# A change to a kernel

A Trainium2 kernel in raw Bass. Each change is traced through the code before it is run; then its result is given, and at the end why.

## The inputs

From the reference program:

~~~python
kernel_name = 'mk_decoder_postln_d1_seqx_r4_be1f2b'
~~~

The reference program's inputs, by name, type and shape:

~~~text
x: float32 [16, 128, 256]
ctx_1024: float32 [16, 128, 256]
L0_attn_Wq: float32 [256, 256]
L0_attn_bq: float32 [256]
L0_attn_Wk: float32 [256, 256]
L0_attn_bk: float32 [256]
L0_attn_Wv: float32 [256, 256]
L0_attn_bv: float32 [256]
L0_attn_Wo: float32 [256, 256]
L0_attn_bo: float32 [256]
L0_attn_ln_g: float32 [256]
L0_attn_ln_b: float32 [256]
L0_xattn_Wq: float32 [256, 256]
L0_xattn_bq: float32 [256]
L0_xattn_Wk: float32 [256, 256]
L0_xattn_bk: float32 [256]
L0_xattn_Wv: float32 [256, 256]
L0_xattn_bv: float32 [256]
L0_xattn_Wo: float32 [256, 256]
L0_xattn_bo: float32 [256]
L0_ffn_wg1: float32 [256, 64]
L0_ffn_bg1: float32 [64]
L0_ffn_wg2: float32 [64, 8]
L0_ffn_w_in: float32 [8, 256, 512]
L0_ffn_w_out: float32 [8, 512, 256]
~~~

## The kernel

This version passes the check below. Parts that the changes do not touch are left out, as marked.

~~~python
from contextlib import ExitStack
import numpy as np
import concourse.bass as bass
from concourse import mybir
f32 = mybir.dt.float32
f16 = mybir.dt.float16
bf16 = mybir.dt.bfloat16
ACT = mybir.ActivationFunctionType
ALU = mybir.AluOpType
AX = mybir.AxisListType
NB, S, D = 16, 128, 256
NH, DH = 16, 16
NE, HID, G = 8, 512, 64
P = 128
KC = D // P
HC = HID // P
WSCALE = 256.0
PSCALE = 64.0
EPS = 1e-5
GT = 4
HALVES = 2
TW = HALVES * P
MAXT = (2 * NB * S + NE * (TW - 1)) // TW
TR = 4
MAXI = -(-MAXT // TR)
MAXC = MAXI * TR * HALVES
SPARE = TW
MAGIC = 1.5 * 2 ** 23
CQV, CK, CO, CQ2, CK2, CV2, CO2 = 0, 512, 768, 1024, 1280, 1536, 1792
NPW = 2048
RQV, RO, RV2, RO2, NROW = 0, 512, 768, 1024, 1280
VK, VK2, VQ2, VG, VB, NVEC = 0, 2, 4, 6, 8, 10
def decoder_layer(nc, x, ctx, wpack, rows, vecs, wg1, bg1, wg2, w_in, w_out, out):
    x2d = nc.dram_tensor("x2d", (NB * S + SPARE, D), f32).ap()
    tokens = nc.dram_tensor("tokens", (NB * S + SPARE, D), f32).ap()
    es = ExitStack()
    with es:
        def sb(name, shape, dt=f32):
            return es.enter_context(nc.sbuf_tensor(name, shape, dt))
        def pair(name, shape, dt=f32):
            return [sb(f"{name}{i}", shape, dt) for i in range(2)]
        def sem(name):
            return es.enter_context(nc.semaphore(name))
# ... lines 44 to 48 left out
        neghalf = sb("neghalf", [P, NB])
# ... lines 50 to 57 left out
        X = pair("X", [P, D])
        C = pair("C", [P, D])
        XTh = pair("XTh", [P, KC, P], f16)
        XTl = pair("XTl", [P, KC, P], f16)
        QV = pair("QV", [P, 2 * D])
        qmax = pair("qmax", [P, NH])
        QS = pair("QS", [P, D])
        QE = pair("QE", [P, D])
        kmax = pair("kmax", [P, KC])
        knb = pair("knb", [P, KC])
        KE = pair("KE", [P, KC, P])
        ksum = pair("ksum", [P, KC])
        krec = pair("krec", [P, KC])
        QKT = pair("QKT", [P, 2 * KC, P])
        ST = pair("ST", [P, KC, P + 8])
        qrec = pair("qrec", [P, NH])
        ON = pair("ON", [P, D])
        OL = pair("OL", [P, D])
        OTh = pair("OTh", [P, KC, P], f16)
        OTl = pair("OTl", [P, KC, P], f16)
        XB = pair("XB", [P, D])
# ... lines 79 to 93 left out
        EW = sb("EW", [P, NE, 2, 2048], f16)
# ... lines 95 to 99 left out
        NM = pair("NM", [P, 2, 64], bf16)
        MT = pair("MT", [P, P], bf16)
        EX = pair("EX", [P, 4, P])
# ... lines 103 to 109 left out
        X2 = pair("X2", [P, D])
        rows_all = sb("rows_all", [P, NB, D])
        X2Th = pair("X2Th", [P, KC, P], f16)
        X2Tl = pair("X2Tl", [P, KC, P], f16)
        x_v = x.rearrange("(i p) s d -> i p s d", p=2)
        ctx_v = ctx.rearrange("(i p) s d -> i p s d", p=2)
        rows_v = rows_all[:].rearrange("q (i p) d -> q i p d", p=2)
        tokens_v = tokens[0:NB * S].rearrange("(i p s) d -> i p s d", p=2, s=S)
        x2d_v = x2d[0:NB * S].rearrange("(i p s) d -> i p s d", p=2, s=S)
        wg1_f = sb("wg1_f", [P, KC, G])
        wg1h = sb("wg1h", [P, KC, G], f16)
        wg1l = sb("wg1l", [P, KC, G], f16)
# ... lines 122 to 124 left out
        GG = scratch[0:G, 0:NB * P]
        GG_v = GG.rearrange("g (i p t) -> g i p t", p=2, t=P)
        L = sb("L", [P, NB, NE])
        lmax = sb("lmax", [P, NB])
        LE = sb("LE", [P, NB, NE])
        lsum = sb("lsum", [P, NB])
        lrec = sb("lrec", [P, NB])
        PR = sb("PR", [P, NB, NE])
        lower = sb("lower", [P, NE, NE])
        number = sb("number", [P, NB], mybir.dt.int32)
        number_f = sb("number_f", [P, NB])
        along_i = sb("along_i", [P, P], mybir.dt.int32)
        along = sb("along", [P, P])
        spare_i = sb("spare_i", [P, MAXI * TR, HALVES], mybir.dt.int32)
        spare_f = sb("spare_f", [P, MAXC])
        down8 = sb("down8", [P, NE])
        down8_i = sb("down8_i", [P, NE], mybir.dt.int32)
        before = sb("before", [P, P], f16)
        ones = sb("ones", [P, P], f16)
        blank = sb("blank", [P, HALVES, D])
        top = sb("top", [P, 2, NB])
        rest = sb("rest", [P, NB, NE])
        score = sb("score", [P, NB, NE])
# ... lines 148 to 151 left out
        over = sb("over", [P, NE, NB])
# ... lines 153 to 156 left out
        SL = sb("SL", [P, NB, NE])
        spick = sb("spick", [P, 2, NB, NE])
        slot_f = sb("slot_f", [P, 2, NB])
        column = sb("column", [P, 2, NB])
        place_in = sb("place_in", [P, 2, NB])
        odd_col = sb("odd_col", [P, 2, NB])
        shift = sb("shift", [P, 2, NB])
        table = sb("table", [P, MAXC])
        home = sb("home", [P, MAXC], mybir.dt.int32)
        gate = sb("gate", [P, MAXC])
        passed = sb("passed", [P, MAXI * TR, NE])
        texp_f = sb("texp_f", [P, MAXI * TR])
        texp = sb("texp", [P, MAXI * TR], mybir.dt.int32)
        EW_v = EW[:].rearrange("q e l (p n) -> q e l p n", p=2)
        EWF = [scratch[:, 2048 + 1024 * p:3072 + 1024 * p] for p in range(2)]
        TX = [sb(f"TX{k}", [P, HALVES, D]) for k in range(TR)]
        TXh = [t[:].bitcast(f16).rearrange("p (c t) -> p c t", c=KC) for t in (QS[0], QS[1])]
        TXl = [t[:].bitcast(f16).rearrange("p (c t) -> p c t", c=KC) for t in (XB[0], XB[1])]
        HF = [scratch[:, 1024 * k:1024 * k + 1024].rearrange("p (h t) -> p h t", h=HC) for k in range(2)]
        HH = [t[:].bitcast(f16).rearrange("p (h t) -> p h t", h=HC) for t in QV]
        HL = [t[:].rearrange("p j t -> p (j t)").bitcast(f16).rearrange("p (h t) -> p h t", h=HC) for t in EX]
        Y = [t[:].rearrange("p c t -> p (c t)").rearrange("p (f d) -> p f d", f=HALVES) for t in QKT]
        HOT = [t[:].rearrange("p k n -> p (k n)").bitcast(f32).rearrange("p (b t) -> p b t", b=NB) for t in (wh, wl)]
        COLS = rows_all[:].rearrange("p b d -> p (b d)")[:, 0:2 * NB * 2 * MAXC]\
            .rearrange("p (k b v c) -> p k b v c", k=2, b=NB, v=2)
        HOTC = scratch[:, 0:2 * NB * MAXC].rearrange("p (k b c) -> p k b c", k=2, b=NB)
        from_rows = [sb(f"from_rows{k}", [P, HALVES], mybir.dt.int32) for k in range(TR)]
        to_rows = [sb(f"to_rows{k}", [P, HALVES], mybir.dt.int32) for k in range(TR)]
        home_v = home[:].rearrange("q (i k f) -> q i k f", k=TR, f=HALVES)
        gate_v = gate[:].rearrange("q (i k f) -> q i k f", k=TR, f=HALVES)
        texp_v = texp[0:1, :].rearrange("q (i k) -> q i k", k=TR)
        fst = sb("fst", [P, NB, 6])
        fmv = sb("fmv", [P, NB, 2])
        fnm = sb("fnm", [P, NB])
        fve = sb("fve", [P, NB])
        frs = sb("frs", [P, NB])
        bank = [es.enter_context(nc.psum_tensor(f"bank{i}", [P, 512], f32)) for i in range(8)]
        def chunks(t, n, w=P):
            return t[:, 0:n * w].rearrange("p (c w) -> p c w", c=n)
        s_w_ld = [sem(f"s_w_ld{q}") for q in range(4)]
        s_rows_ld, s_vec_ld, s_g_ld = sem("s_rows_ld"), sem("s_vec_ld"), sem("s_g_ld")
        s_cst, s_cstb = sem("s_cst"), sem("s_cstb")
# ... lines 199 to 227 left out
        s_x2st = [sem(f"s_x2st{p}") for p in range(2)]
        s_gg, s_l_ps, s_lsb = sem("s_gg"), sem("s_l_ps"), sem("s_lsb")
        s_gh, s_gcp = sem("s_gh"), sem("s_gcp")
        s_ewld = [sem(f"s_ewld{q}") for q in range(2)]
        s_tok = [sem(f"s_tok{q}") for q in range(2)]
        s_cnt_sel = sem("s_cnt_sel")
        s_spare, s_cnt_ps, s_slot = sem("s_spare"), sem("s_cnt_ps"), sem("s_slot")
        s_from, s_to = sem("s_from"), sem("s_to")
        s_hot, s_cols, s_tab_ps, s_table = sem("s_hot"), sem("s_cols"), sem("s_tab_ps"), sem("s_table")
        s_tld = [[sem(f"s_tld{k}{f}") for f in range(HALVES)] for k in range(TR)]
        s_tT, s_tTh, s_tTl = sem("s_tT"), sem("s_tTh"), sem("s_tTl")
        s_y, s_texp = sem("s_y"), sem("s_texp")
        s_yld4 = [sem(f"s_yld{g}") for g in range(NB // GT)]
        s_blank = sem("s_blank")
        s_ewh, s_ewl, s_up, s_hf = sem("s_ewh"), sem("s_ewl"), sem("s_up"), sem("s_hf")
        s_hh, s_hl, s_dn, s_accs = sem("s_hh"), sem("s_hl"), sem("s_dn"), [sem(f"s_acc{f}") for f in range(HALVES)]
        s_acc0, s_acc1 = s_accs
        s_fbs, s_fmv, s_fve, s_frs = sem("s_fbs"), sem("s_fmv"), sem("s_fve"), sem("s_frs")
        s_fy, s_outs = sem("s_fy"), sem("s_outs")
        SC_BANK, NAT_BANK = (6, 0, 1, 5), (4, 5, 3, 7)
        def past(row, back):
            return not isinstance(row, int) or row >= back
        def split3(pe, dst, a_h, a_l, b_h, b_l, n=KC):
            for c in range(n):
                for i, (a, b) in enumerate(((a_h, b_h), (a_h, b_l), (a_l, b_h))):
                    last = pe.matmul(dst, a(c), b(c), start=(c == 0 and i == 0), stop=(c == n - 1 and i == 2))
            return last
        def within(t):
            return not isinstance(t, int) or t < MAXT
        def upto(n):
            return min(n, NB) if isinstance(n, int) else n
        def pipeline(eng, order, emit):
            steps = [(word[:-2], int(word[-1])) for word in order.split()]
            def iteration(half, odd, live):
                for step, lag in steps:
                    if lag in live:
                        at = odd - lag
                        emit(step, 2 * half + at, at % 2, half + at // 2)
            def peeled(i):
                iteration(i // 2, i % 2, [lag for lag in range(5) if 0 <= i - lag < NB])
            for i in range(6):
                peeled(i)
            with eng.Fori(3, NB // 2) as half:
                for odd in range(2):
                    iteration(half, odd, range(5))
            for i in range(NB, NB + 4):
                peeled(i)
        block = es.enter_context(nc.Block())
        @block.sync
        def _(sp):
            sp.dma_start(vec[:], vecs).then_inc(s_vec_ld, 16)
            for q in range(4):
                sp.dma_start(stage[:, :, 512 * q:512 * q + 512], wpack[:, :, 512 * q:512 * q + 512])\
                  .then_inc(s_w_ld[q], 16)
                if q == 0:
                    sp.dma_start(rowb[:], rows.partition_broadcast(P)).then_inc(s_rows_ld, 16)
            sp.dma_start(wg1_f[:], wg1).then_inc(s_g_ld, 16)
            sp.dma_start(bg1_c[:], bg1).then_inc(s_g_ld, 16)
            sp.dma_start(wg2_f[:], wg2).then_inc(s_g_ld, 16)
            sp.wait_ge(s_blank, 2)
            for dst in (x2d, tokens):
                sp.dma_start(dst[NB * S:NB * S + SPARE, :].rearrange("(f s) d -> s f d", f=HALVES), blank[:])\
                  .then_inc(s_spare, 16)
            def expert_part(e, p, piece):
                if piece >= 2:
                    sp.wait_ge(s_ewl, piece - 1)
                sp.dma_start(EWF[p].rearrange("p (k n) -> p k n", k=(KC, HC)[p]), (w_in, w_out)[p][e])\
                  .then_inc(s_ewld[p], 16)
            def emit(step, b, p, half):
                if step == "load":
                    if past(b, 2):
                        sp.wait_ge(s_xb, b - 1)
                    if past(b, 2):
                        sp.wait_ge(s_xT, b - 1)
                    sp.dma_start(X[p][:], x_v[half, p]).then_inc(s_xld[p], 16)
                    if past(b, 2):
                        sp.wait_ge(s_cT, b - 1)
                    sp.dma_start(C[p][:], ctx_v[half, p]).then_inc(s_cld[p], 16)
                if step == "weights" and isinstance(b, int) and b in (2, 3):
                    sp.wait_ge(s_wsp_l, 4 * KC + 1)
                    expert_part(0, p, p)
                if step == "weights" and not isinstance(b, int):
                    sp.wait_ge(s_ewl, b - 5)
                    sp.dma_start(EWF[p].rearrange("p (k n) -> p k n", k=(KC, HC)[p]), (w_in, w_out)[p][half - 2])\
                      .then_inc(s_ewld[p], 16)
                if step == "keep":
                    sp.wait_ge(s_x2, b + 1)
                    sp.dma_start(tokens_v[half, p], X2[p][:]).then_inc(s_tok[p], 16)
                    sp.dma_start(x2d_v[half, p], X2[p][:]).then_inc(s_x2st[p], 16)
            pipeline(sp, "load/0 weights/0 keep/3", emit)
            for piece in range(12, 2 * NE):
                expert_part(piece // 2, piece % 2, piece)
            sp.wait_ge(s_acc0, 16 * MAXT)
            sp.wait_ge(s_acc1, 16 * MAXT)
            for g in range(NB // GT):
                sp.dma_start(rows_all[:, GT * g:GT * g + GT, :],
                             tokens[0:NB * S].rearrange("(b s) d -> s b d", s=S)[:, GT * g:GT * g + GT, :])\
                  .then_inc(s_yld4[g], 16)
            for g in range(NB // GT):
                sp.wait_ge(s_fy, GT * (g + 1))
                sp.dma_start(out.rearrange("b p d -> p b d")[:, GT * g:GT * g + GT, :],
                             rows_all[:, GT * g:GT * g + GT, :]).then_inc(s_outs, 16)
            sp.wait_ge(s_outs, 16 * (NB // GT))
        @block.gpsimd
        def _(pool):
            pool.memset(ident[:], 0.0).then_inc(s_cst, 1)
            pool.memset(identb[:], 0.0).then_inc(s_cst, 1)
            pool.memset(blockmask[:], 1.0).then_inc(s_cst, 1)
            pool.memset(pick[:], 0.0).then_inc(s_cst, 1)
            pool.memset(lower[:], 1.0).then_inc(s_cst, 1)
            pool.memset(neghalf[:], -0.5).then_inc(s_cst, 1)
            for p in range(2):
                pool.memset(NM[p][:], 0.0).then_inc(s_cst, 1)
                pool.memset(V2[p][:], 1.0).then_inc(s_cst, 1)
            pool.memset(before[:], 1.0).then_inc(s_cst, 1)
            pool.memset(ones[:], 1.0).then_inc(s_cst, 1)
            pool.memset(selh[:], 0.0).then_inc(s_blank, 1)
            pool.memset(blank[:], 0.0).then_inc(s_blank, 1)
            pool.iota(number[:], [[P, NB]], base=0, channel_multiplier=1).then_inc(s_cst, 1)
            pool.iota(along_i[:], [[1, P]], base=0, channel_multiplier=0).then_inc(s_cst, 1)
            pool.iota(spare_i[:], [[0, MAXI * TR], [P, HALVES]], base=NB * S, channel_multiplier=1).then_inc(s_cst, 1)
            pool.iota(down8_i[:], [[-1, NE]], base=NE, channel_multiplier=0).then_inc(s_cst, 1)
            pool.wait_ge(s_cst, 16)
            for t in (ident, identb):
                pool.affine_select(out=t[:], in_=t[:], compare_op=ALU.not_equal, fill=1.0, base=0,
                                   pattern=[[-1, P]], channel_multiplier=1).then_inc(s_cstb, 1)
            bm = blockmask[:].rearrange("p (g d) -> p g d", g=8)
            pool.affine_select(out=bm, in_=bm, compare_op=ALU.is_ge, fill=0.0, base=0,
                               pattern=[[-DH, 8], [0, DH]], channel_multiplier=1).then_inc(s_cstb, 1)
            pool.wait_ge(s_cstb, 3)
            pool.affine_select(out=bm, in_=bm, compare_op=ALU.is_ge, fill=0.0, base=DH - 1,
                               pattern=[[DH, 8], [0, DH]], channel_multiplier=-1).then_inc(s_cstb, 1)
            for q in range(2):
                pool.affine_select(out=pick[:], in_=pick[:], compare_op=ALU.not_equal, fill=1.0, base=-64 * q,
                                   pattern=[[-1, 8], [0, P]], channel_multiplier=1).then_inc(s_cstb, 1)
                pool.wait_ge(s_cstb, 5 + q)
            pool.affine_select(out=before[:], in_=before[:], compare_op=ALU.is_ge, fill=0.0, base=-1,
                               pattern=[[1, P]], channel_multiplier=-1).then_inc(s_cstb, 1)
            pool.affine_select(out=lower[:], in_=lower[:], compare_op=ALU.is_ge, fill=0.0, base=-1,
                               pattern=[[1, NE], [-1, NE]], channel_multiplier=0).then_inc(s_cstb, 1)
            def norm(n, p, b, src, dst, signal):
                pool.wait_ge(s_ve[n], b + 1)
                pool.tensor_tensor(rstd[n][p][:], veps[n][p][:], neghalf[:, 0:1], ALU.pow).then_inc(s_rs[n], 1)
                pool.wait_ge(s_cstb, 8)
                pool.wait_ge(s_nm[n], b + 1)
                pool.wait_ge(s_rs[n], b + 1)
                pool.tensor_scalar(dst, src, nmu[n][p][:], rstd[n][p][:], ALU.add, ALU.mult).then_inc(signal, 1)
            def emit(step, b, p, half):
# ... lines 376 to 410 left out
                if step == "norm2":
                    if past(b, 2):
                        pool.wait_ge(s_x2T, b - 1)
                    if past(b, 2):
                        pool.wait_ge(s_x2st[p], 8 * b - 8 * p)
                    if past(b, 2):
                        pool.wait_ge(s_tok[p], 8 * b - 8 * p)
                    norm(2, p, b, R2[p][:], X2[p][:], s_x2)
            pipeline(pool, "xb/0 exl3/2 qs/0 norm0/0 exl0/1 norm2/3 exl1/1 norm1/0 x1b/0 exl2/1", emit)
            def gather(i, k):
                if past(i, 1):
                    pool.wait_ge(s_tT, TR * (i - 1) + k + 1)
                pool.tensor_copy(from_rows[k][:], home_v[:, i, k, :]).then_inc(s_from, 1)
                pool.wait_ge(s_from, TR * i + k + 1)
                for f in range(HALVES):
                    pool.nop(nofuse=True)
                    pool.indirect_dma_start(TX[k][:, f, :], None, x2d,
                                            bass.IndirectOffsetOnAxis(ap=from_rows[k][:, f:f + 1], axis=0))\
                        .then_inc(s_tld[k][f], 16)
            def add_up(i, k):
                t = TR * i + k
                pool.wait_ge(s_y, 2 * t + 2)
                if past(t, 1):
                    pool.wait_ge(s_acc0, 16 * t)
                if past(t, 1):
                    pool.wait_ge(s_acc1, 16 * t)
                pool.tensor_copy(to_rows[k % 2][:], home_v[:, i, k, :]).then_inc(s_to, 1)
                pool.wait_ge(s_to, t + 1)
                for f in range(HALVES):
                    pool.nop(nofuse=True)
                    pool.indirect_dma_start(tokens, bass.IndirectOffsetOnAxis(ap=to_rows[k % 2][:, f:f + 1], axis=0),
                                            Y[k % 2][:, f, :], None, compute_op=ALU.add).then_inc(s_accs[f], 16)
            pool.wait_ge(s_spare, 32)
            for p in range(2):
                pool.wait_ge(s_x2st[p], 8 * NB)
                pool.wait_ge(s_tok[p], 8 * NB)
            pool.wait_ge(s_table, 2)
            for k in range(TR):
                gather(0, k)
            def tiles(i):
                for k in range(TR):
                    gather(i + 1, k)
                    add_up(i, k)
            tiles(0)
            with pool.Fori(1, MAXI - 2) as i:
                tiles(i)
            for i in range(MAXI - 2, MAXI):
                for k in range(TR):
                    if TR * (i + 1) + k < MAXT:
                        gather(i + 1, k)
                    if TR * i + k < MAXT:
                        add_up(i, k)
            for g in range(NB // GT):
                pool.wait_ge(s_fve, g + 1)
                pool.tensor_tensor(frs[:, GT * g:GT * g + GT], fve[:, GT * g:GT * g + GT],
                                   neghalf[:, 0:GT], ALU.pow).then_inc(s_frs, 1)
        @block.scalar
        def _(act):
            for q in range(4):
# ... lines 470 to 472 left out
                act.activation(wh[:, :, 512 * q:512 * q + 512], stage[:, :, 512 * q:512 * q + 512],
                               ACT.Copy, scale=PSCALE).then_inc(s_wsp_h, 1)
            def gate_hidden(g):
                act.wait_ge(s_gcp, 4 * g + 4)
                act.activation(GG[:, 512 * g:512 * g + 512], GG[:, 512 * g:512 * g + 512], ACT.Gelu,
                               bias=bg1_c[:], scale=1.0 / WSCALE).then_inc(s_gg, 1)
            def copy(dst, src, signal):
                act.activation(dst, src, ACT.Copy).then_inc(signal, 1)
            def emit(step, b, p, half):
                if step == "XTh":
                    act.wait_ge(s_xT, b + 1)
# ... lines 484 to 585 left out
            for piece in range(10, 2 * NE):
                e, p = piece // 2, piece % 2
                act.wait_ge(s_ewld[p], 16 * e + 16)
                act.activation(EW_v[:, e, 0, p, :], EWF[p], ACT.Copy, scale=WSCALE).then_inc(s_ewh, 1)
            def tile_high(t, k):
                act.wait_ge(s_tT, t + 1)
                if past(t, 2):
                    act.wait_ge(s_up, t - 1)
                copy(TXh[k % 2][:], bank[6 + k % 2][:, :].rearrange("p (c t) -> p c t", c=KC), s_tTh)
            def hidden(t, k):
                act.wait_ge(s_up, t + 1)
                if past(t, 2):
                    act.wait_ge(s_hl, 2 * (t - 1))
                for g in range(2):
                    act.activation(HF[k % 2][:, 2 * g:2 * g + 2, :],
                                   bank[2 * (k % 2) + g][:, :].rearrange("p (h t) -> p h t", h=2),
                                   ACT.Gelu, scale=1.0 / WSCALE).then_inc(s_hf, 1)
            def gated(i, k):
                t = TR * i + k
                act.wait_ge(s_dn, t + 1)
                if past(t, 2):
                    act.wait_ge(s_acc0, 16 * (t - 1))
                if past(t, 2):
                    act.wait_ge(s_acc1, 16 * (t - 1))
                for f in range(HALVES):
                    act.activation(Y[k % 2][:, f, :], bank[4 + k % 2][:, f * D:(f + 1) * D], ACT.Copy,
                                   scale=gate_v[:, i, k, f:f + 1]).then_inc(s_y, 1)
            act.wait_ge(s_table, 2)
            tile_high(0, 0)
            tile_high(1, 1)
            hidden(0, 0)
            def tiles(i, n=TR):
                for k in range(n):
                    if within(TR * i + k + 2):
                        tile_high(TR * i + k + 2, k + 2)
                    if within(TR * i + k + 1):
                        hidden(TR * i + k + 1, k + 1)
                    gated(i, k)
            tiles(0)
            with act.Fori(1, MAXI - 1) as i:
                tiles(i)
            tiles(MAXI - 1, MAXT - TR * (MAXI - 1))
        @block.vector
        def _(dve):
            chain = [0]
            def small(op):
                chain[0] += 1
                op.then_inc(s_prep, 1)
                dve.wait_ge(s_prep, chain[0])
# ... lines 635 to 638 left out
            def weights_low(q):
                dve.wait_ge(s_wsp_h, q + 1)
                cols = slice(512 * q, 512 * q + 512)
                for c in range(KC):
                    dve.scalar_tensor_tensor(wl[:, c, cols], stage[:, c, cols], PSCALE, wh[:, c, cols],
                                             ALU.mult, ALU.subtract).then_inc(s_wsp_l, 1)
            weights_low(0)
            dve.wait_ge(s_bo_ps, 1)
# ... lines 647 to 649 left out
            for c in range(KC):
                dve.tensor_scalar(stage[:, c, CO:CO + D], stage[:, c, CO:CO + D], vec[:, VG + c:VG + c + 1],
                                  None, ALU.mult).then_inc(s_wo_fold, 1)
            dve.wait_ge(s_cstb, 8)
            small(dve.tensor_tensor(mask4[:], blockmask[:, 0:P // 2:DH], blockmask[:, P // 2:P:DH], ALU.add))
            for p in range(2):
                for c in range(KC):
                    small(dve.tensor_copy(ST[p][:, c, P:P + 8], blockmask[:, 0:P:DH]))
            small(dve.tensor_copy(number_f[:], number[:]))
            small(dve.tensor_copy(along[:], along_i[:]))
            small(dve.tensor_copy(spare_f[:], spare_i[:].rearrange("p t f -> p (t f)")))
            small(dve.tensor_copy(down8[:], down8_i[:]))
            small(dve.tensor_scalar(bq2s[:], vec[:, VQ2:VQ2 + KC], PSCALE, None, ALU.mult))
            small(dve.tensor_scalar(bk2s[:], vec[:, VK2:VK2 + KC], PSCALE, None, ALU.mult))
# ... lines 664 to 667 left out
            dve.scalar_tensor_tensor(wg1l[:], wg1_f[:], WSCALE, wg1h[:], ALU.mult, ALU.subtract)\
               .then_inc(s_wsp_l, 1)
            def low(dst, src, high, high_done, signal, row):
                dve.wait_ge(high_done, row + 1)
                dve.tensor_tensor(dst, src, high, ALU.subtract).then_inc(signal, 1)
            def stats(n, p, b, src, ready, parts=1):
                dve.wait_ge(ready, parts * b + parts)
                dve.bn_stats(bst[n][p][:], src).then_inc(s_bs[n], 1)
                dve.wait_ge(s_cstb, 8)
                dve.wait_ge(s_bs[n], b + 1)
                dve.bn_aggr(mv[n][p][:], bst[n][p][:]).then_inc(s_mv[n], 1)
                dve.wait_ge(s_mv[n], b + 1)
                if past(b, 2):
                    dve.wait_ge((s_ln0, s_x1, s_x2)[n], b - 1)
                dve.tensor_scalar(veps[n][p][:], mv[n][p][:, 1:2], EPS, None, ALU.add).then_inc(s_ve[n], 1)
                dve.tensor_scalar(nmu[n][p][:], mv[n][p][:, 0:1], -1.0, None, ALU.mult).then_inc(s_nm[n], 1)
# ... lines 684 to 853 left out
            small(dve.tensor_scalar(column[:], column[:], MAGIC, None, ALU.add))
            small(dve.tensor_scalar(column[:], column[:], MAGIC, None, ALU.subtract))
            dve.scalar_tensor_tensor(place_in[:], column[:], -float(P), slot_f[:], ALU.mult, ALU.add).then_inc(s_slot, 1)
            small(dve.tensor_scalar(odd_col[:], column[:], 0.5, -0.25, ALU.mult, ALU.add))
            small(dve.tensor_scalar(odd_col[:], odd_col[:], MAGIC, None, ALU.add))
            small(dve.tensor_scalar(odd_col[:], odd_col[:], MAGIC, None, ALU.subtract))
            small(dve.scalar_tensor_tensor(odd_col[:], odd_col[:], -2.0, column[:], ALU.mult, ALU.add))
            dve.wait_ge(s_slot, 1)
            small(dve.scalar_tensor_tensor(shift[:], odd_col[:], -float(P), place_in[:], ALU.mult, ALU.subtract))
            small(dve.scalar_tensor_tensor(shift[:], shift[:], -float(NB * S),
                                           number_f[:].unsqueeze(1).to_broadcast([P, 2, NB]), ALU.add, ALU.add))
            small(dve.tensor_scalar(top[:], top[:], 1.0 / WSCALE, None, ALU.mult))
            dve.wait_ge(s_ao2, NB)
            dve.wait_ge(s_gg, 4)
# ... lines 868 to 896 left out
            def tile_low(t, k):
                dve.wait_ge(s_tTh, t + 1)
                if past(t, 2):
                    dve.wait_ge(s_up, t - 1)
                dve.tensor_tensor(TXl[k % 2][:], bank[6 + k % 2][:, :].rearrange("p (c t) -> p c t", c=KC),
                                  TXh[k % 2][:], ALU.subtract).then_inc(s_tTl, 1)
            def split_hidden(t, k):
                for g in range(2):
                    part = slice(2 * g, 2 * g + 2)
                    dve.wait_ge(s_cstb, 8)
                    dve.wait_ge(s_hf, 2 * t + g + 1)
                    if past(t, 2):
                        dve.wait_ge(s_dn, t - 1)
                    dve.tensor_copy(HH[k % 2][:, part, :], HF[k % 2][:, part, :]).then_inc(s_hh, 1)
                    dve.wait_ge(s_hh, 2 * t + g + 1)
                    dve.tensor_tensor(HL[k % 2][:, part, :], HF[k % 2][:, part, :], HH[k % 2][:, part, :], ALU.subtract)\
                       .then_inc(s_hl, 1)
            tile_low(0, 0)
            tile_low(1, 1)
            split_hidden(0, 0)
            def tiles(i, n=TR):
                for k in range(n):
                    if within(TR * i + k + 2):
                        tile_low(TR * i + k + 2, k + 2)
                    if within(TR * i + k + 1):
                        split_hidden(TR * i + k + 1, k + 1)
            tiles(0)
            with dve.Fori(1, MAXI - 1) as i:
                tiles(i)
            tiles(MAXI - 1, MAXT - TR * (MAXI - 1))
            for g in range(NB // GT):
                rows4 = range(GT * g, GT * g + GT)
                for b in rows4:
                    if b % GT == 0:
                        dve.wait_ge(s_yld4[g], 16)
                    dve.bn_stats(fst[:, b, :], rows_all[:, b, :]).then_inc(s_fbs, 1)
                for b in rows4:
                    dve.wait_ge(s_fbs, b + 1)
                    dve.bn_aggr(fmv[:, b, :], fst[:, b, :]).then_inc(s_fmv, 1)
                dve.wait_ge(s_fmv, GT * (g + 1))
                dve.tensor_scalar(fve[:, GT * g:GT * g + GT], fmv[:, GT * g:GT * g + GT, 1], EPS, None, ALU.add)\
                   .then_inc(s_fve, 1)
            for b in range(NB):
                if b % GT == 0:
                    dve.wait_ge(s_frs, b // GT + 1)
                dve.tensor_scalar(rows_all[:, b, :], rows_all[:, b, :], fmv[:, b, 0:1], frs[:, b:b + 1],
                                  ALU.subtract, ALU.mult).then_inc(s_fy, 1)
        @block.tensor
        def _(pe):
            pe.wait_ge(s_w_ld[1], 16)
# ... lines 947 to 953 left out
            def w(t, col, width):
                return lambda c: t[:, c, col:col + width]
            def feature_major(dst, col, th, tl, signal):
                for f in range(KC):
                    last = split3(pe, dst[:, f * P:(f + 1) * P],
                                  w(wh, col + f * P, P), w(wl, col + f * P, P),
                                  lambda c: th[:, c, :], lambda c: tl[:, c, :])
                last.then_inc(signal, 1)
            def token_major(dst, col, width, th, tl, signal):
                split3(pe, dst, lambda c: th[:, c, :], lambda c: tl[:, c, :],
                       w(wh, col, width), w(wl, col, width)).then_inc(signal, 1)
            def turn(dst, src, n, signal):
                for c in range(n):
                    last = pe.transpose(dst[:, c * P:(c + 1) * P], src(c), ident[:])
                last.then_inc(signal, 1)
            def gate_logits(g):
                pe.wait_ge(s_exh, 4 * NB)
                pe.wait_ge(s_gg, g + 1)
                for b in range(4 * g, 4 * g + 4):
                    last = pe.matmul(bank[0][:, b * NE:(b + 1) * NE], GG[:, b * P:(b + 1) * P], wg2_f[:],
                                     start=True, stop=True)
                last.then_inc(s_l_ps, 1)
# ... lines 976 to 1141 left out
            def tile_turn(i, k):
                t = TR * i + k
                for f in range(HALVES):
                    pe.wait_ge(s_tld[k][f], 16 * i + 16)
                if past(t, 2):
                    pe.wait_ge(s_tTl, t - 1)
                for f in range(HALVES):
                    for c in range(KC):
                        last = pe.transpose(bank[6 + k % 2][:, c * TW + f * P:c * TW + (f + 1) * P],
                                            TX[k][:, f, c * P:(c + 1) * P], ident[:])
                last.then_inc(s_tT, 1)
            def expert_of(i, k):
                return pe.value_load(texp_v[:, i + k // TR, k % TR:k % TR + 1], min_val=0, max_val=NE - 1)
            def up(t, k, e):
                pe.wait_ge(s_tTl, t + 1)
                if past(t, 2):
                    pe.wait_ge(s_hf, 2 * (t - 1))
                wi_h, wi_l = (EW_v[:, e, lo, 0, :].rearrange("p (k h) -> p k h", k=KC) for lo in range(2))
                for h in range(HC):
                    last = split3(pe, bank[2 * (k % 2) + h // 2][:, h % 2 * TW:(h % 2 + 1) * TW],
                                  lambda c: wi_h[:, c, h * P:(h + 1) * P], lambda c: wi_l[:, c, h * P:(h + 1) * P],
                                  lambda c: TXh[k % 2][:, c, :], lambda c: TXl[k % 2][:, c, :])
                last.then_inc(s_up, 1)
# ... lines 1165 to 1186 left out
            def tiles(i, n=TR):
                e, e_next = expert_of(i, 0), expert_of(i, 1)
                for k in range(n):
                    if within(TR * i + k + 2):
                        tile_turn(i + (k + 2) // TR, (k + 2) % TR)
                    if within(TR * i + k + 1):
                        up(TR * i + k + 1, k + 1, e_next)
                    e, e_next = e_next, down(TR * i + k, k, e, (i, k + 2) if k + 1 < n else None)
# ... lines 1195 to 1198 left out
def kernel(**inputs):
# ... lines 1200 to 1202 left out
    def chunked(m):
        return m.reshape(-1, P, m.shape[-1]).transpose(1, 0, 2)
    order = ["attn_Wq", "attn_Wv", "attn_Wk", "attn_Wo", "xattn_Wq", "xattn_Wk", "xattn_Wv", "xattn_Wo"]
# ... lines 1206 to 1223 left out
    args = [nc.dram_tensor(k, v.shape, mybir.dt.from_np(v.dtype), kind="ExternalInput").ap()
            for k, v in arrays.items()]
    out = nc.dram_tensor("out", (NB, S, D), f32, kind="ExternalOutput").ap()
# ... lines 1227 to 1230 left out
~~~

## The check

Each version is built for the chip and then run in the instruction-level simulator with its race detector on. The run must end, and the outputs must be finite and agree with the reference within bounds. A version can fail by a data race, a semaphore race, a deadlock, NaN or inf, wrong values, a read of memory that it has not written, or a refusal by the build. The simulator fills memory that was never written with NaN and refuses most reads of bytes that still belong to an earlier tile.

## Change 1, to the kernel above

~~~diff
--- before.py
+++ after.py
@@ -31,8 +31,8 @@
 RQV, RO, RV2, RO2, NROW = 0, 512, 768, 1024, 1280
 VK, VK2, VQ2, VG, VB, NVEC = 0, 2, 4, 6, 8, 10
 def decoder_layer(nc, x, ctx, wpack, rows, vecs, wg1, bg1, wg2, w_in, w_out, out):
-    x2d = nc.dram_tensor("x2d", (NB * S + SPARE, D), f32).ap()
-    tokens = nc.dram_tensor("tokens", (NB * S + SPARE, D), f32).ap()
+    x2d = nc.dram_tensor("x2d", (2 * NB * S + SPARE, D), f32).ap()
+    parts = nc.dram_tensor("parts", (2 * NB * S + SPARE, D), f32).ap()
     es = ExitStack()
     with es:
         def sb(name, shape, dt=f32):
@@ -114,8 +114,7 @@
         x_v = x.rearrange("(i p) s d -> i p s d", p=2)
         ctx_v = ctx.rearrange("(i p) s d -> i p s d", p=2)
         rows_v = rows_all[:].rearrange("q (i p) d -> q i p d", p=2)
-        tokens_v = tokens[0:NB * S].rearrange("(i p s) d -> i p s d", p=2, s=S)
-        x2d_v = x2d[0:NB * S].rearrange("(i p s) d -> i p s d", p=2, s=S)
+        x2d_v = [x2d[k * NB * S:(k + 1) * NB * S].rearrange("(i p s) d -> i p s d", p=2, s=S) for k in range(2)]
         wg1_f = sb("wg1_f", [P, KC, G])
         wg1h = sb("wg1h", [P, KC, G], f16)
         wg1l = sb("wg1l", [P, KC, G], f16)
@@ -131,8 +130,8 @@
         lrec = sb("lrec", [P, NB])
         PR = sb("PR", [P, NB, NE])
         lower = sb("lower", [P, NE, NE])
-        number = sb("number", [P, NB], mybir.dt.int32)
-        number_f = sb("number_f", [P, NB])
+        number = sb("number", [P, 2, NB], mybir.dt.int32)
+        number_f = sb("number_f", [P, 2, NB])
         along_i = sb("along_i", [P, P], mybir.dt.int32)
         along = sb("along", [P, P])
         spare_i = sb("spare_i", [P, MAXI * TR, HALVES], mybir.dt.int32)
@@ -168,6 +167,8 @@
         texp_f = sb("texp_f", [P, MAXI * TR])
         texp = sb("texp", [P, MAXI * TR], mybir.dt.int32)
         EW_v = EW[:].rearrange("q e l (p n) -> q e l p n", p=2)
+        PT = [EW[:, 2 * k:2 * k + 2, :, :].rearrange("q e l n -> q (e l n)").bitcast(f32)
+              .rearrange("q (b d) -> q b d", b=NB) for k in range(2)]
         EWF = [scratch[:, 2048 + 1024 * p:3072 + 1024 * p] for p in range(2)]
         TX = [sb(f"TX{k}", [P, HALVES, D]) for k in range(TR)]
         TXh = [t[:].bitcast(f16).rearrange("p (c t) -> p c t", c=KC) for t in (QS[0], QS[1])]
@@ -180,9 +181,6 @@
         COLS = rows_all[:].rearrange("p b d -> p (b d)")[:, 0:2 * NB * 2 * MAXC]\
             .rearrange("p (k b v c) -> p k b v c", k=2, b=NB, v=2)
         HOTC = scratch[:, 0:2 * NB * MAXC].rearrange("p (k b c) -> p k b c", k=2, b=NB)
-        from_rows = [sb(f"from_rows{k}", [P, HALVES], mybir.dt.int32) for k in range(TR)]
-        to_rows = [sb(f"to_rows{k}", [P, HALVES], mybir.dt.int32) for k in range(TR)]
-        home_v = home[:].rearrange("q (i k f) -> q i k f", k=TR, f=HALVES)
         gate_v = gate[:].rearrange("q (i k f) -> q i k f", k=TR, f=HALVES)
         texp_v = texp[0:1, :].rearrange("q (i k) -> q i k", k=TR)
         fst = sb("fst", [P, NB, 6])
@@ -229,21 +227,21 @@
         s_gg, s_l_ps, s_lsb = sem("s_gg"), sem("s_l_ps"), sem("s_lsb")
         s_gh, s_gcp = sem("s_gh"), sem("s_gcp")
         s_ewld = [sem(f"s_ewld{q}") for q in range(2)]
-        s_tok = [sem(f"s_tok{q}") for q in range(2)]
         s_cnt_sel = sem("s_cnt_sel")
         s_spare, s_cnt_ps, s_slot = sem("s_spare"), sem("s_cnt_ps"), sem("s_slot")
-        s_from, s_to = sem("s_from"), sem("s_to")
+        s_x2ld = sem("s_x2ld")
         s_hot, s_cols, s_tab_ps, s_table = sem("s_hot"), sem("s_cols"), sem("s_tab_ps"), sem("s_table")
         s_tld = [[sem(f"s_tld{k}{f}") for f in range(HALVES)] for k in range(TR)]
         s_tT, s_tTh, s_tTl = sem("s_tT"), sem("s_tTh"), sem("s_tTl")
         s_y, s_texp = sem("s_y"), sem("s_texp")
-        s_yld4 = [sem(f"s_yld{g}") for g in range(NB // GT)]
+        s_yld = [sem(f"s_yld{g}") for g in range(NB // GT)]
         s_blank = sem("s_blank")
         s_ewh, s_ewl, s_up, s_hf = sem("s_ewh"), sem("s_ewl"), sem("s_up"), sem("s_hf")
-        s_hh, s_hl, s_dn, s_accs = sem("s_hh"), sem("s_hl"), sem("s_dn"), [sem(f"s_acc{f}") for f in range(HALVES)]
-        s_acc0, s_acc1 = s_accs
-        s_fbs, s_fmv, s_fve, s_frs = sem("s_fbs"), sem("s_fmv"), sem("s_fve"), sem("s_frs")
+        s_hh, s_hl, s_dn = sem("s_hh"), sem("s_hl"), sem("s_dn")
+        s_put = [[sem(f"s_put{k}{f}") for f in range(HALVES)] for k in range(2)]
+        s_fst, s_fve, s_frs = sem("s_fst"), sem("s_fve"), sem("s_frs")
         s_fy, s_outs = sem("s_fy"), sem("s_outs")
+        s_fs0, s_fnm = sem("s_fs0"), sem("s_fnm")
         SC_BANK, NAT_BANK = (6, 0, 1, 5), (4, 5, 3, 7)
         def past(row, back):
             return not isinstance(row, int) or row >= back
@@ -285,9 +283,8 @@
             sp.dma_start(bg1_c[:], bg1).then_inc(s_g_ld, 16)
             sp.dma_start(wg2_f[:], wg2).then_inc(s_g_ld, 16)
             sp.wait_ge(s_blank, 2)
-            for dst in (x2d, tokens):
-                sp.dma_start(dst[NB * S:NB * S + SPARE, :].rearrange("(f s) d -> s f d", f=HALVES), blank[:])\
-                  .then_inc(s_spare, 16)
+            sp.dma_start(x2d[2 * NB * S:2 * NB * S + SPARE, :].rearrange("(f s) d -> s f d", f=HALVES), blank[:])\
+              .then_inc(s_spare, 16)
             def expert_part(e, p, piece):
                 if piece >= 2:
                     sp.wait_ge(s_ewl, piece - 1)
@@ -312,17 +309,26 @@
                       .then_inc(s_ewld[p], 16)
                 if step == "keep":
                     sp.wait_ge(s_x2, b + 1)
-                    sp.dma_start(tokens_v[half, p], X2[p][:]).then_inc(s_tok[p], 16)
-                    sp.dma_start(x2d_v[half, p], X2[p][:]).then_inc(s_x2st[p], 16)
+                    sp.dma_start(x2d_v[0][half, p], X2[p][:]).then_inc(s_x2st[p], 16)
+                    sp.dma_start(x2d_v[1][half, p], X2[p][:]).then_inc(s_x2st[p], 16)
             pipeline(sp, "load/0 weights/0 keep/3", emit)
             for piece in range(12, 2 * NE):
                 expert_part(piece // 2, piece % 2, piece)
-            sp.wait_ge(s_acc0, 16 * MAXT)
-            sp.wait_ge(s_acc1, 16 * MAXT)
+            sp.wait_ge(s_tab_ps, 1)
+            sp.wait_ge(s_x2st[0], 16 * NB)
+            sp.wait_ge(s_x2st[1], 16 * NB)
             for g in range(NB // GT):
                 sp.dma_start(rows_all[:, GT * g:GT * g + GT, :],
-                             tokens[0:NB * S].rearrange("(b s) d -> s b d", s=S)[:, GT * g:GT * g + GT, :])\
-                  .then_inc(s_yld4[g], 16)
+                             x2d[0:NB * S].rearrange("(b s) d -> s b d", s=S)[:, GT * g:GT * g + GT, :])\
+                  .then_inc(s_x2ld, 16)
+            for f in range(HALVES):
+                sp.wait_ge(s_put[0][f], 16 * ((MAXT + 1) // 2))
+                sp.wait_ge(s_put[1][f], 16 * (MAXT // 2))
+            for g in range(NB // GT):
+                for k in range(2):
+                    sp.dma_start(PT[k][:, GT * g:GT * g + GT, :],
+                                 parts[k * NB * S:(k + 1) * NB * S].rearrange("(b s) d -> s b d", s=S)
+                                 [:, GT * g:GT * g + GT, :]).then_inc(s_yld[g], 16)
             for g in range(NB // GT):
                 sp.wait_ge(s_fy, GT * (g + 1))
                 sp.dma_start(out.rearrange("b p d -> p b d")[:, GT * g:GT * g + GT, :],
@@ -343,9 +349,9 @@
             pool.memset(ones[:], 1.0).then_inc(s_cst, 1)
             pool.memset(selh[:], 0.0).then_inc(s_blank, 1)
             pool.memset(blank[:], 0.0).then_inc(s_blank, 1)
-            pool.iota(number[:], [[P, NB]], base=0, channel_multiplier=1).then_inc(s_cst, 1)
+            pool.iota(number[:].rearrange("q k b -> q (k b)"), [[P, 2 * NB]], base=0, channel_multiplier=1).then_inc(s_cst, 1)
             pool.iota(along_i[:], [[1, P]], base=0, channel_multiplier=0).then_inc(s_cst, 1)
-            pool.iota(spare_i[:], [[0, MAXI * TR], [P, HALVES]], base=NB * S, channel_multiplier=1).then_inc(s_cst, 1)
+            pool.iota(spare_i[:], [[0, MAXI * TR], [P, HALVES]], base=2 * NB * S, channel_multiplier=1).then_inc(s_cst, 1)
             pool.iota(down8_i[:], [[-1, NE]], base=NE, channel_multiplier=0).then_inc(s_cst, 1)
             pool.wait_ge(s_cst, 16)
             for t in (ident, identb):
@@ -412,58 +418,45 @@
                     if past(b, 2):
                         pool.wait_ge(s_x2T, b - 1)
                     if past(b, 2):
-                        pool.wait_ge(s_x2st[p], 8 * b - 8 * p)
-                    if past(b, 2):
-                        pool.wait_ge(s_tok[p], 8 * b - 8 * p)
+                        pool.wait_ge(s_x2st[p], 16 * b - 16 * p)
                     norm(2, p, b, R2[p][:], X2[p][:], s_x2)
             pipeline(pool, "xb/0 exl3/2 qs/0 norm0/0 exl0/1 norm2/3 exl1/1 norm1/0 x1b/0 exl2/1", emit)
-            def gather(i, k):
-                if past(i, 1):
-                    pool.wait_ge(s_tT, TR * (i - 1) + k + 1)
-                pool.tensor_copy(from_rows[k][:], home_v[:, i, k, :]).then_inc(s_from, 1)
-                pool.wait_ge(s_from, TR * i + k + 1)
+            def gather(t):
+                if t >= TR:
+                    pool.wait_ge(s_tT, t - TR + 1)
                 for f in range(HALVES):
                     pool.nop(nofuse=True)
-                    pool.indirect_dma_start(TX[k][:, f, :], None, x2d,
-                                            bass.IndirectOffsetOnAxis(ap=from_rows[k][:, f:f + 1], axis=0))\
-                        .then_inc(s_tld[k][f], 16)
-            def add_up(i, k):
-                t = TR * i + k
+                    pool.indirect_dma_start(TX[t % TR][:, f, :], None, x2d,
+                                            bass.IndirectOffsetOnAxis(ap=home[:, HALVES * t + f:HALVES * t + f + 1], axis=0))\
+                        .then_inc(s_tld[t % TR][f], 16)
+            def put(t):
                 pool.wait_ge(s_y, 2 * t + 2)
-                if past(t, 1):
-                    pool.wait_ge(s_acc0, 16 * t)
-                if past(t, 1):
-                    pool.wait_ge(s_acc1, 16 * t)
-                pool.tensor_copy(to_rows[k % 2][:], home_v[:, i, k, :]).then_inc(s_to, 1)
-                pool.wait_ge(s_to, t + 1)
                 for f in range(HALVES):
                     pool.nop(nofuse=True)
-                    pool.indirect_dma_start(tokens, bass.IndirectOffsetOnAxis(ap=to_rows[k % 2][:, f:f + 1], axis=0),
-                                            Y[k % 2][:, f, :], None, compute_op=ALU.add).then_inc(s_accs[f], 16)
-            pool.wait_ge(s_spare, 32)
+                    pool.indirect_dma_start(parts, bass.IndirectOffsetOnAxis(ap=home[:, HALVES * t + f:HALVES * t + f + 1], axis=0),
+                                            Y[t % 2][:, f, :], None).then_inc(s_put[t % 2][f], 16)
+            pool.wait_ge(s_spare, 16)
             for p in range(2):
-                pool.wait_ge(s_x2st[p], 8 * NB)
-                pool.wait_ge(s_tok[p], 8 * NB)
+                pool.wait_ge(s_x2st[p], 16 * NB)
             pool.wait_ge(s_table, 2)
-            for k in range(TR):
-                gather(0, k)
-            def tiles(i):
-                for k in range(TR):
-                    gather(i + 1, k)
-                    add_up(i, k)
-            tiles(0)
-            with pool.Fori(1, MAXI - 2) as i:
-                tiles(i)
-            for i in range(MAXI - 2, MAXI):
-                for k in range(TR):
-                    if TR * (i + 1) + k < MAXT:
-                        gather(i + 1, k)
-                    if TR * i + k < MAXT:
-                        add_up(i, k)
+            for t in range(TR):
+                gather(t)
+            for t in range(MAXT):
+                if t + TR < MAXT:
+                    gather(t + TR)
+                put(t)
             for g in range(NB // GT):
-                pool.wait_ge(s_fve, g + 1)
-                pool.tensor_tensor(frs[:, GT * g:GT * g + GT], fve[:, GT * g:GT * g + GT],
-                                   neghalf[:, 0:GT], ALU.pow).then_inc(s_frs, 1)
+                rows4 = slice(GT * g, GT * g + GT)
+                pool.wait_ge(s_x2ld, 16 * (NB // GT))
+                pool.wait_ge(s_yld[g], 32)
+                pool.tensor_tensor(rows_all[:, rows4, :], rows_all[:, rows4, :], PT[0][:, rows4, :], ALU.add)\
+                    .then_inc(s_fs0, 1)
+                if g >= 1:
+                    pool.wait_ge(s_fve, g)
+                    pool.tensor_tensor(frs[:, GT * g - GT:GT * g], fve[:, GT * g - GT:GT * g],
+                                       neghalf[:, 0:GT], ALU.pow).then_inc(s_frs, 1)
+            pool.wait_ge(s_fve, NB // GT)
+            pool.tensor_tensor(frs[:, NB - GT:NB], fve[:, NB - GT:NB], neghalf[:, 0:GT], ALU.pow).then_inc(s_frs, 1)
         @block.scalar
         def _(act):
             for q in range(4):
@@ -604,9 +597,9 @@
                 t = TR * i + k
                 act.wait_ge(s_dn, t + 1)
                 if past(t, 2):
-                    act.wait_ge(s_acc0, 16 * (t - 1))
+                    act.wait_ge(s_put[k % 2][0], 16 * (TR // 2 * i + k // 2))
                 if past(t, 2):
-                    act.wait_ge(s_acc1, 16 * (t - 1))
+                    act.wait_ge(s_put[k % 2][1], 16 * (TR // 2 * i + k // 2))
                 for f in range(HALVES):
                     act.activation(Y[k % 2][:, f, :], bank[4 + k % 2][:, f * D:(f + 1) * D], ACT.Copy,
                                    scale=gate_v[:, i, k, f:f + 1]).then_inc(s_y, 1)
@@ -625,6 +618,11 @@
             with act.Fori(1, MAXI - 1) as i:
                 tiles(i)
             tiles(MAXI - 1, MAXT - TR * (MAXI - 1))
+            for b in range(NB):
+                if b % GT == 0:
+                    act.wait_ge(s_fnm, b // GT + 1)
+                act.activation(rows_all[:, b, :], rows_all[:, b, :], ACT.Identity, scale=frs[:, b:b + 1],
+                               bias=fnm[:, b:b + 1]).then_inc(s_fy, 1)
         @block.vector
         def _(dve):
             chain = [0]
@@ -860,8 +858,8 @@
             small(dve.scalar_tensor_tensor(odd_col[:], odd_col[:], -2.0, column[:], ALU.mult, ALU.add))
             dve.wait_ge(s_slot, 1)
             small(dve.scalar_tensor_tensor(shift[:], odd_col[:], -float(P), place_in[:], ALU.mult, ALU.subtract))
-            small(dve.scalar_tensor_tensor(shift[:], shift[:], -float(NB * S),
-                                           number_f[:].unsqueeze(1).to_broadcast([P, 2, NB]), ALU.add, ALU.add))
+            small(dve.scalar_tensor_tensor(shift[:], shift[:], -float(2 * NB * S),
+                                           number_f[:], ALU.add, ALU.add))
             small(dve.tensor_scalar(top[:], top[:], 1.0 / WSCALE, None, ALU.mult))
             dve.wait_ge(s_ao2, NB)
             dve.wait_ge(s_gg, 4)
@@ -924,23 +922,25 @@
             with dve.Fori(1, MAXI - 1) as i:
                 tiles(i)
             tiles(MAXI - 1, MAXT - TR * (MAXI - 1))
+            def shift_rows(g):
+                rows4 = slice(GT * g, GT * g + GT)
+                dve.wait_ge(s_frs, g + 1)
+                dve.scalar_tensor_tensor(fnm[:, rows4], fmv[:, rows4, 0], -1.0, frs[:, rows4], ALU.mult, ALU.mult)\
+                   .then_inc(s_fnm, 1)
             for g in range(NB // GT):
-                rows4 = range(GT * g, GT * g + GT)
-                for b in rows4:
-                    if b % GT == 0:
-                        dve.wait_ge(s_yld4[g], 16)
-                    dve.bn_stats(fst[:, b, :], rows_all[:, b, :]).then_inc(s_fbs, 1)
-                for b in rows4:
-                    dve.wait_ge(s_fbs, b + 1)
-                    dve.bn_aggr(fmv[:, b, :], fst[:, b, :]).then_inc(s_fmv, 1)
-                dve.wait_ge(s_fmv, GT * (g + 1))
-                dve.tensor_scalar(fve[:, GT * g:GT * g + GT], fmv[:, GT * g:GT * g + GT, 1], EPS, None, ALU.add)\
-                   .then_inc(s_fve, 1)
-            for b in range(NB):
-                if b % GT == 0:
-                    dve.wait_ge(s_frs, b // GT + 1)
-                dve.tensor_scalar(rows_all[:, b, :], rows_all[:, b, :], fmv[:, b, 0:1], frs[:, b:b + 1],
-                                  ALU.subtract, ALU.mult).then_inc(s_fy, 1)
+                rows4 = slice(GT * g, GT * g + GT)
+                dve.wait_ge(s_fs0, g + 1)
+                small(dve.tensor_tensor(rows_all[:, rows4, :], rows_all[:, rows4, :], PT[1][:, rows4, :], ALU.add))
+                for b in range(GT * g, GT * g + GT):
+                    dve.bn_stats(fst[:, b, :], rows_all[:, b, :]).then_inc(s_fst, 1)
+                for b in range(GT * g, GT * g + GT):
+                    dve.wait_ge(s_fst, 2 * GT * g + b % GT + 1)
+                    dve.bn_aggr(fmv[:, b, :], fst[:, b, :]).then_inc(s_fst, 1)
+                dve.wait_ge(s_fst, 2 * GT * (g + 1))
+                dve.tensor_scalar(fve[:, rows4], fmv[:, rows4, 1], EPS, None, ALU.add).then_inc(s_fve, 1)
+                if g >= 1:
+                    shift_rows(g - 1)
+            shift_rows(NB // GT - 1)
         @block.tensor
         def _(pe):
             pe.wait_ge(s_w_ld[1], 16)
~~~

### Trace

1. Hunks in order.
   - DRAM: `x2d` grows to 2·2048+256 = 4352 rows; `tokens` goes and `parts` (4352 rows) arrives.
   - `x2d_v` becomes two views.
   - `number`, `number_f` become [P, 2, NB].
   - `PT` aliases `EW`.
   - `from_rows`, `to_rows`, `home_v` go.
   - Semaphores: `s_tok`, `s_from`, `s_to`, `s_accs`, `s_fbs`, `s_fmv` go; `s_x2ld`, `s_put`, `s_fst`, `s_fs0`, `s_fnm` arrive; `s_yld4` becomes `s_yld`.
   - Sync: one blank store, two `x2d` stores per row, early load of `rows_all`, loads of `PT`.
   - GpSimd: iota bases, `norm2` wait, unrolled `gather`/`put`, tail adds and pow.
   - Scalar: `gated` waits, final normalisation.
   - Vector: `shift` constant, new tail.

2. Constants. MAXT = (4096 + 8·255)//256 = 23, MAXI = 6, MAXC = 48. The iota `[[P, 2 * NB]]` gives p + 128·(16k+b) = 2048k + 128b + p, which is choice k's row of token (b, p). `spare_i` is 4096 + 128f + p. The shift is −128·odd − place − 4096 + number, so spare plus shift lands on 2048k + token. The largest is 4351, inside 4352 rows. The tile columns and table building are partly left out, but the removed `unsqueeze(1).to_broadcast` had the same [P, 2, NB] shape, so the operands still fit.

3. Can `x2d` be gathered before it is stored? The keep step adds 32 per row to `s_x2st[p]`; eight rows of a parity give 256 = `16 * NB`, which both GpSimd and sync await. In `norm2`, b = 2, p = 0 waits 32; b = 9, p = 1 waits 128, which is four earlier odd rows at 32; b = 15 waits 224, seven rows. Two DMAs share the semaphore, but each wait asks for the full total of all issued, and the next pair is issued only after `s_x2` moves on. The spare rows have `s_spare` 16 from one DMA. Both halves hold X2, so row 2048+token gathers the same data.

4. `gather(t)` reads `home` directly. Its writer is ordered by `s_table` ≥ 2, the same wait that preceded the old copy out of `home`. Slot reuse: t = 4 waits `s_tT` ≥ 1, t = 13 waits 10, t = 22 waits 19; each is the turn that read `TX[t % 4]`. `s_tld[k][f]` has one DMA in flight, since tile t−4's turn waited for its full count. `put(t)` follows `gather(t+4)`, whose wait needs only tile t's turn, already needed for `s_y`. No cycle.

5. `gated` against `put`. t = 4i+k awaits 16·(2i + k//2): t = 2 waits 16 on parity 0; t = 11 (i=2, k=3) waits 80, five odd puts 1,3,5,7,9; t = 22 waits 176, eleven even puts. The preceding put of that parity is thus complete before Y is rewritten. Only one put per parity and half is in flight, so each count is unambiguous. Sync ends with 192 on parity 0 and 176 on parity 1: twelve even and eleven odd tiles.

6. The removed waits are `s_acc0`/`s_acc1` ≥ 16·t in `add_up`, which had ordered each tile behind the one before. Can put(t) and put(t−1) write the same row? Real rows are unique: each (k, token) has one slot. Padding slots are not unique across tiles: row 4096+128f+p recurs wherever slot (f, p) is empty. put(t−2) is ordered before put(t) through `gated`, but put(t−1) is not awaited. Wholly empty tail tiles, or adjacent partly filled last tiles of small experts, therefore store to the same spare rows with no semaphore between. The Trainium skill's DMA page says two DMAs on one engine or queue are not ordered, so issue order does not close this.

7. What does that overlap touch? `parts` is read only as `parts[k * NB * S:(k + 1) * NB * S]`, rows 0–4095, so no value depends on the winner. These are plain writes, so no read-modify-write is lost. Whether overlap occurs depends on counts of the drawn routing: 23 is the worst case, so some empty tail tiles are likely. Whether a data-dependent indirect destination is compared row by row is not shown. The passing code had f = 0 and f = 1 both outstanding into `tokens`, so a comparison by whole tensor without queue order would already have refused it. A row-exact comparison remains the open risk.

8. Are all 4096 `parts` rows written before the read? Each token's two choices have slots within 23 tiles because MAXT covers the worst padding. The loads follow all four `s_put` totals. Nothing there is unwritten.

9. `PT[0]` is experts 0–1, `PT[1]` experts 2–3: 2·2·2048 f16 = 16 KiB per partition = 16·256 f32. The load follows every put, hence every `s_y`, every `s_dn` and the in-order matmuls behind it. Weight splits into `EW` precede the matmuls that read them. `down` is partly left out, but `s_dn` at t+1 marks tile t for `gated`.

10. Early `rows_all` load. COLS occupies 3072 of its 4096 words. Sync waits `s_tab_ps` ≥ 1. The incrementing matmuls are left out, so whether one increment covers the whole table cannot be read here; the name and the single count suggest that it does. Four loads share `s_x2ld`, and the only wait is for the full 64.

11. Tail, group by group. GpSimd adds `PT[0]` after 64 on `s_x2ld` and 32 on `s_yld[g]`, both full totals; all operands are SBUF fp32. Vector waits `s_fs0` ≥ g+1, which carries the `PT[1]` load too, and adds through `small`, whose self-wait orders the following `bn_stats`. Is `s_fst` ambiguous? For g = 0 stats bring 1–4; aggregations wait 1–4 and bring 5–8; `fve` waits 8. For g = 3 the waits are 25–28, then 32. Every increment comes from the Vector queue, which the Trainium skill calls strict FIFO, so value n always names the same instruction.

12. Cycle check. GpSimd g = 1 adds first, then waits `s_fve` ≥ 1, which Vector gives at the end of g = 0 without `s_frs`. Vector g = 1 waits `s_fs0` ≥ 2, already issued, signals `s_fve` 2, then waits `s_frs` ≥ 1. g = 3 likewise; the last pow waits `s_fve` 4 and `shift_rows(3)` waits `s_frs` 4. It drains.

13. Final Scalar step. `s_fnm` ≥ b//4+1 follows `frs` and the `PT[1]` add. `fnm` is declared already and written by `shift_rows` first. x·rstd − mean·rstd equals the old form. Pointer scale and bias are both legal, and the skill lists identity among the cheap functions every set carries. Sync stores after `s_fy` 4, 8, 12, 16. Space hardly changes: the eight 8-byte tiles are removed, and `number` and `number_f` gain 64 bytes each.

14. Forecast. Counts, indices, aliasing and waits agree everywhere printed. The riskiest access is the unordered spare-row store of put(t) against put(t−1); it is harmless to values because only rows below 4096 are read, but it could be reported as a DRAM race if indirect rows are resolved exactly and the queue is not taken as order. A pass is more likely than that report.

Verdict before the run: it passes the check (chance of passing: 64 in 100).

### Result

The version failed with a data race.

~~~text
RaceCondition: Single-core race (core 0)
WRITE(parts) without proper synchronization with prior op WRITE(parts) that updates s_put10 to 16, but this WRITE only waited on s_put10 >= 0. Both are SDMA packets (numbered per (queue, engine) ring, over the whole run, in the order their producers registered them): prior is packet #14 on SWDGE queue 0 (qPoolDynamic) engine 8; current is packet #18 on SWDGE queue 0 (qPoolDynamic) engine 8: same ring (engine 8), but no packet from #14 up to (not including) #18 carries DMB or WB, and a bit on the later packet itself orders nothing before it. Remedy: DMB or WB on the earlier packet (or one betwe [cut]
Prior Instruction I-738 :  PL DMACopy out=[dt.float32@parts_set:[[256, 4352], [1, 256]]] in=[dt.float32@QKT1_set:[[512, 128], [1, 256]], dt.int32@home_set+2:[[48, 128], [1, 1]], R[Pool_last_index_736]] queue=qPoolDynamic mode=Copy oob_is_err=True cce_op=AluOpType.bypass single_packet=False ant_dge_precooked=False  update:S[s_put10]+=16
Current Instruction I-756 :  PL DMACopy out=[dt.float32@parts_set:[[256, 4352], [1, 256]]] in=[dt.float32@QKT0_set:[[512, 128], [1, 256]], dt.int32@home_set+4:[[48, 128], [1, 1]], R[Pool_last_index_754]] queue=qPoolDynamic mode=Copy oob_is_err=True cce_op=AluOpType.bypass single_packet=False ant_dge_precooked=False  update:S[s_put00]+=16
~~~

## Trying a fix

Step 6 found this: `home_set+2` feeding `s_put10` is put(1), half 0; `home_set+4` feeding `s_put00` is put(2), half 0, which waited on `s_put10` >= 0. Packets #14 and #18 share a ring, unordered; the message is cut. Each put must await its predecessor's full counts.

~~~diff
--- before.py
+++ after.py
@@ -432,4 +432,7 @@
             def put(t):
                 pool.wait_ge(s_y, 2 * t + 2)
+                if t >= 1:
+                    for f in range(HALVES):
+                        pool.wait_ge(s_put[(t - 1) % 2][f], 16 * ((t + 1) // 2))
                 for f in range(HALVES):
                     pool.nop(nofuse=True)
~~~

put(1) waits for 16 on parity 0, put(2) for 16 on parity 1, and put(22) for 176 on parity 1, its eleven odd puts. Each awaited store is already issued, so no cycle arises, and the next increment of that semaphore comes after the wait. Repeated spare rows are then ordered across all engines. No memory is added. The main risk is a second fault in the new tail or the early `rows_all` load, hidden until now. Chance of passing: 83 in 100.

The patched version passed the check.

The pass confirms that the missing order between successive puts was the fault, and it shows no second one; the patched version was not run on a chip. It cures the race but adds more order than needed: real rows are unique and only spare rows of the same half repeat, yet no two tiles' stores overlap now, and later gathers wait behind them on GpSimd. "Each put must await its predecessor's full counts" is false: spare rows in `spare_i` that differ between successive tiles, with `shift` and the padding of both `x2d` and `parts` to match, would also do, because put(t−2) is already complete before put(t).

## Why change 1 failed

Two SDMA packets that write the same DRAM bytes can be ordered by a semaphore wait between them or, within one ring, by a DMB or WB bit on the earlier packet or one between; the message reports the missing wait and the missing bits, and the Trainium skill's DMA page agrees that DMAs on one queue are not ordered. Before the change, `pool.wait_ge(s_acc0, 16 * t)` and its `s_acc1` twin kept each tile's accumulating scatters behind those of the tile before.

The message names no row, and the lines that fill `home` are left out. Each real row should belong to one slot, so the rows that tiles 1 and 2 share are likely spare ones. Only the checker objects: these are plain copies, and `parts` is read only below row 4096. No chip run shows it.

The trace in hindsight. Step 6 found the missing wait. Step 7 then let it go: "so no value depends on the winner". It treated harmlessness to the output as weight against a report, though the check lists a data race on its own.

Step 7 itself noted that a row-exact comparison "remains the open risk", and step 6 had already ruled out queue order. What remained was whether rows meet. `put` runs unconditionally for all 23 tiles, with 5888 slots for 4096 assignments, so 1792 are empty. Unless the experts need at least 22 tiles, the last two tiles are wholly empty and share every spare row. Step 14 nevertheless forecast a pass.

To carry over. When a change drops the wait between successive indirect scatters, list every row that two outstanding scatters can both name, padding rows included. Two unordered writes to a dump row that nobody reads are still a race to the checker.
